# A change to a kernel

A Trainium2 kernel in Tile for eight cores. Each change is traced through the code before it is run; then its result is given, and at the end why.

## The inputs

From the reference program:

~~~python
kernel_name = 'mk_xattn_ffn_d1_seqx_r2_272f84'
~~~

The reference program's inputs, by name, type and shape, before any split over the cores:

~~~text
x: bfloat16 [2, 1024, 2048]
ctx_4096: bfloat16 [2, 2048, 2048]
L0_xattn_x1_scale: bfloat16 [1]
L0_xattn_x1_zp: bfloat16 [1]
L0_xattn_x2_scale: bfloat16 [1]
L0_xattn_x2_zp: bfloat16 [1]
L0_ffn_W_base: bfloat16 [2048, 2048]
L0_ffn_b_base: bfloat16 [2048]
L0_ffn_W_router: bfloat16 [8, 2048]
L0_ffn_lora_A: bfloat16 [8, 16, 2048]
L0_ffn_lora_B: bfloat16 [8, 2048, 16]
~~~

## The kernel

This version passes the check below.

~~~python
from contextlib import ExitStack
import concourse.bass as bass
import concourse.tile as tile
from concourse import mybir
from concourse.masks import make_identity
from concourse.libnrt import PhysicalAddress, get_dma_mask_from_physical, logical_to_physical_core_id
BF = mybir.dt.bfloat16
FP16 = mybir.dt.float16
F32 = mybir.dt.float32
U32 = mybir.dt.uint32
OP = mybir.AluOpType
AF = mybir.ActivationFunctionType
ET = mybir.EngineType
def input_shard_spec():
    return {
        "x": ("core_a", ("core_b", "hbm"), None),
        "ctx_4096": ("core_a", None, None),
        "L0_ffn_lora_A": (None, None, ("core_a", "core_b", "hbm")),
        "L0_ffn_W_router": (None, ("core_a", "core_b", "hbm")),
    }
def kernel(tc, ins, outs):
    nc = tc.nc
    x = ins["x"][:].flatten_outer_dims()
    ctx = ins["ctx_4096"][:].flatten_outer_dims()
    W = ins["L0_ffn_W_base"][:]
    bvec = ins["L0_ffn_b_base"][:]
    Wr = ins["L0_ffn_W_router"][:]
    lA = ins["L0_ffn_lora_A"][:].rearrange("e r d -> (e r) d")
    lB = ins["L0_ffn_lora_B"][:]
    out = outs[0][:].flatten_outer_dims()
    outv = out.rearrange("(r t p) d -> t p r d", r=8, t=2)
    NK = 16
    groups = [list(range(8))]
    def after(a, b):
        tc.add_manual_dep(
            a.ins,
            b.ins.name,
            mybir.DependencyInfo(mybir.DependencyClass.Sync, mybir.DependencyReason.DATA),
            reason="order",
        )
    with (
        tc.sbuf_pool(name="big", bufs=1) as big,
        tc.sbuf_pool(name="sm", bufs=1) as sm,
        tc.psum_pool(name="ps", bufs=8) as psp,
        tc.manual_schedule(engines={ET.PE, ET.DVE, ET.Activation, ET.Pool, ET.SP}),
    ):
        xs = [sm.tile([128, 2048], BF, name=f"xs{t}") for t in range(2)]
        brow = sm.tile([128, 512], BF, name="brow")
        onesb = sm.tile([128, 128], BF, name="onesb")
        nc.vector.memset(onesb[:], 1.0)
        qs = sm.tile([128, 4], BF, name="qs")
        qn = ("L0_xattn_x1_scale", "L0_xattn_x2_scale", "L0_xattn_x1_zp", "L0_xattn_x2_zp")
        for c in range(4):
            (nc.scalar if c % 2 else nc.sync).dma_start(
                out=xs[0][:, 512 * c : 512 * c + 512], in_=x[0:128, 512 * c : 512 * c + 512]
            )
        def load_q(i, eng):
            eng.dma_start(out=qs[:, i : i + 1], in_=ins[qn[i]][:].partition_broadcast(128))
        nc.gpsimd.dma_start(out=brow[0:128:32, :], in_=bvec.rearrange("(a b) -> a b", a=4))
        load_q(0, nc.gpsimd)
        load_q(1, nc.gpsimd)
        load_q(2, nc.scalar)
        ctxs = [big.tile([128, 2, 2048], BF, name=f"ctx{p}") for p in range(8)]
        ctx_loads = []
        def load_ctx(k):
            ctx_loads.append(nc.sync.dma_start(out=ctxs[k // 2][:, k % 2, :], in_=ctx[128 * k : 128 * k + 128, :]))
        load_ctx(0)
        load_q(3, nc.sync)
        nc.sync.dma_start(out=xs[1][:], in_=x[128:256, :])
        pid = nc.sync.partition_id()
        Wn = big.tile([128, 2, 2048], BF, name="Wn")
        def load_w(ob):
            n = 32 if ob else 64
            for i in range(128 // n):
                nc.sync.dma_start(
                    out=Wn[n * i : n * i + n, ob, :], in_=W[bass.ds(pid * n + 1024 * ob + 8 * n * i, n), :]
                )
        lBn = sm.tile([128, 2, 8, 16], BF, name="lBn")
        lAn = sm.tile([128, 256], BF, name="lAn")
        Wrn = sm.tile([8, 256], BF, name="Wrn")
        load_ctx(1)
        load_w(0)
        load_w(1)
        load_ctx(2)
        load_ctx(3)
        lb = [(0, 0), (0, 1), (1, 0), (1, 1), (1, 2), (1, 3)]
        for k in range(4, 10):
            load_ctx(k)
            ob, i = lb[k - 4]
            n = 32 if ob else 64
            nc.sync.dma_start(
                out=lBn[n * i : n * i + n, ob],
                in_=lB[:, bass.ds(pid * n + 1024 * ob + 8 * n * i, n), :].rearrange("e o r -> o e r"),
            )
        nc.sync.dma_start(out=lAn[:], in_=lA)
        nc.sync.dma_start(out=Wrn[:], in_=Wr)
        for k in range(10, NK):
            load_ctx(k)
        bias = sm.tile([128, 2048], BF, name="bias")
        identb = sm.tile([128, 128], BF, name="identb")
        ident16 = sm.tile([128, 128], FP16, name="ident16")
        iota8 = sm.tile([128, 8], F32, name="iota8")
        mhalf = sm.tile([128, 1], F32, name="mhalf")
        sh = sm.tile([128, 4], F32, name="sh")
        st1 = sm.tile([128, 21], F32, name="st1b")
        warm = sm.tile([128, 1], F32, name="warm")
        nc.gpsimd.memset(mhalf[:], -0.5)
        nc.scalar.activation(warm[:], mhalf[:], AF.Identity, bias=mhalf[:], scale=1.0)
        make_identity(nc, ident16[:])
        nc.gpsimd.tensor_copy(identb[:], ident16[:])
        nc.gpsimd.memset(st1[:, 18:19], 512.0)
        for e in range(8):
            nc.gpsimd.memset(iota8[:, e : e + 1], float(e))
        sc = sm.tile([128, 4], F32, name="sc")
        inv = sm.tile([128, 2], F32, name="inv")
        zo = sm.tile([128, 2], F32, name="zo")
        nzo = sm.tile([128, 2], F32, name="nzo")
        s12 = sm.tile([128, 1], F32, name="s12")
        nsz = sm.tile([128, 1], F32, name="nsz")
        ssq = sm.tile([128, 1], F32, name="ssq")
        def scalars():
            nc.vector.tensor_copy(sc[:, 0:2], qs[:, 0:2])
            nc.vector.tensor_scalar(zo[:, 0:1], qs[:, 2:3], 1024.0, None, OP.add)
            nc.vector.reciprocal(inv[:], sc[:, 0:2])
            nc.vector.tensor_scalar(zo[:, 1:2], qs[:, 3:4], 1024.0, None, OP.add)
            nc.vector.tensor_scalar(nzo[:], zo[:], -1.0, None, OP.mult)
            nc.vector.tensor_tensor(s12[:], sc[:, 0:1], sc[:, 1:2], OP.mult)
            nc.vector.tensor_tensor(nsz[:], s12[:], nzo[:, 1:2], OP.mult)
        xqT = [sm.tile([128, NK, 128], FP16, name=f"xqT{t}") for t in range(2)]
        x1 = [sm.tile([128, 2048], F32, name=f"x1_{t}") for t in range(2)]
        xq = [sm.tile([128, 2048], FP16, name=f"xq{t}") for t in range(2)]
        st = [sm.tile([128, 4, 6], F32, name=f"st{t}") for t in range(4)]
        mv = [sm.tile([128, 2], F32, name=f"mv{t}") for t in range(4)]
        ve = [sm.tile([128, 1], F32, name=f"ve{t}") for t in range(4)]
        rs = [sm.tile([128, 1], F32, name=f"rs{t}") for t in range(4)]
        nm = [sm.tile([128, 1], F32, name=f"nm{t}") for t in range(4)]
        B = [sm.tile([128, 1], F32, name=f"B{t}") for t in range(2)]
        def x_bn(t, c):
            dst = st1[:, 6 * c : 6 * c + 6] if t else st[0][:, c, :]
            nc.vector.bn_stats(dst, xs[t][:, 512 * c : 512 * c + 512])
        def x1_part_act():
            src = xs[1][:, 1536:2048]
            junk = x1[1][:, 0:512]
            nc.scalar.activation(sh[:, 0:1], src[:, 0:1], AF.Identity, scale=-1.0)
            nc.scalar.activation(junk, src, AF.Identity, bias=sh[:, 0:1], scale=1.0, accum_out=sh[:, 1:2])
            nc.scalar.activation(junk, src, AF.Square, bias=sh[:, 0:1], scale=1.0, accum_out=sh[:, 2:3])
        def x1_part_stats():
            nc.vector.scalar_tensor_tensor(sh[:, 3:4], sh[:, 1:2], 1.0 / 512, sh[:, 1:2], OP.mult, OP.mult)
            nc.vector.scalar_tensor_tensor(st1[:, 19:20], sh[:, 1:2], 1.0 / 512, sh[:, 0:1], OP.mult, OP.subtract)
            nc.vector.tensor_tensor(st1[:, 20:21], sh[:, 2:3], sh[:, 3:4], OP.subtract)
        def rstd(i):
            nc.vector.bn_aggr(mv[i][:], st1[:] if i == 1 else st[i][:])
            if i < 2:
                nc.vector.tensor_scalar(ve[i][:], mv[i][:, 1:2], 1e-5, ssq[:], OP.add, OP.mult)
            else:
                nc.vector.tensor_scalar(ve[i][:], mv[i][:, 1:2], 1e-5, None, OP.add)
            nc.gpsimd.tensor_tensor(rs[i][:], ve[i][:], mhalf[:], OP.pow)
        def x_b(t):
            nc.vector.scalar_tensor_tensor(B[t][:], mv[t][:, 0:1], rs[t][:], zo[:, 0:1], OP.mult, OP.subtract)
        def x_q(t, k0, n):
            sl = slice(128 * k0, 128 * (k0 + n))
            nc.vector.tensor_scalar(xq[t][:, sl], xs[t][:, sl], rs[t][:], B[t][:], OP.mult, OP.subtract)
            nc.vector.tensor_scalar(xq[t][:, sl], xq[t][:, sl], 1024.0, 1279.0, OP.max, OP.min)
        def tr(src, k0, n):
            pt = psp.tile([128, n, 128], FP16, name="ps", tag="ps")
            for k in range(n):
                nc.tensor.transpose(pt[:, k, :], src[:, 128 * (k0 + k) : 128 * (k0 + k) + 128], ident16[:])
            return pt
        def trh(dst, src, ident, ks):
            for k in ks:
                for h in range(2):
                    p = slice(64 * h, 64 * h + 64)
                    nc.tensor.transpose(dst[h][:, k, :], src[p, 128 * k : 128 * k + 128], ident[p, p])
        def halfbanks(dtype):
            return [psp.tile([128, NK, 64], dtype, name="ps", tag="ps") for _ in range(2)]
        def x_ev(t, k0, n, pt, eng="a"):
            pt = pt[:, :, :]
            if eng == "v":
                nc.vector.tensor_scalar(xqT[t][:, k0 : k0 + n, :], pt, nzo[:, 0:1], None, OP.add)
                return
            nc.scalar.activation(xqT[t][:, k0 : k0 + n, :], pt, AF.Identity, bias=nzo[:, 0:1], scale=1.0)
        def x_tr(t, k0, n, eng="a"):
            x_ev(t, k0, n, tr(xq[t], k0, n), eng)
        rsum = [sm.tile([128, 1], F32, name=f"rsum{t}") for t in range(2)]
        corr = [sm.tile([128, 1], F32, name=f"corr{t}") for t in range(2)]
        def xc_rowsum(t):
            nc.scalar.activation(
                x1[t][:].bitcast(FP16)[:, 0:2048], xq[t][:], AF.Identity, bias=nzo[:, 0:1], scale=1.0, accum_out=rsum[t][:]
            )
        def xc_add(t):
            nc.vector.tensor_tensor(corr[t][:], rsum[t][:], nsz[:], OP.mult)
            if t:
                nc.scalar.activation(x1[t][:], xs[t][:], AF.Identity, bias=corr[t][:], scale=1.0)
            else:
                nc.vector.tensor_scalar(x1[t][:], xs[t][:], corr[t][:], None, OP.add)
        WTm = big.tile([128, 4, 17, 64], BF, name="WTm")
        ATm = sm.tile([128, 2, 136], BF, name="ATm")
        WTa = [big.tile([128, 8, 17 * 64], BF, name=f"WTa{j}") for j in range(4)]
        ATa = sm.tile([128, 8, 2 * 136], BF, name="ATa")
        def w_tr(ob, gs=(0, 1)):
            pts = []
            for g in gs:
                pt = psp.tile([128, 8, 2, 64], BF, name="ps", tag="ps")
                for kk in range(8):
                    k = 8 * g + kk
                    nc.tensor.transpose(
                        pt[:, kk].rearrange("p j i -> p (j i)"), Wn[:, ob, 128 * k : 128 * k + 128], identb[:]
                    )
                pts.append(pt)
            return pts
        def w_ev(ob, g, pt):
            nc.scalar.copy(
                WTm[:, 2 * ob : 2 * ob + 2, 8 * g : 8 * g + 8, :].rearrange("p j k i -> p k j i"), pt[:]
            )
        def prep_lora():
            pt = psp.tile([128, 1024], BF, name="ps", tag="ps")
            for ob in range(2):
                nc.tensor.transpose(
                    pt[:, 128 * ob : 128 * ob + 128], lBn[:, ob].rearrange("p e r -> p (e r)"), identb[:]
                )
            for kk in range(2):
                nc.tensor.transpose(pt[:, 256 + 128 * kk : 384 + 128 * kk], lAn[:, 128 * kk : 128 * kk + 128], identb[:])
                nc.tensor.transpose(
                    pt[:, 512 + 8 * kk : 520 + 8 * kk], Wrn[:, 128 * kk : 128 * kk + 128], identb[0:8, 0:8]
                )
            nc.scalar.copy(WTm[:, :, 16, :], pt[:, 0:256].rearrange("p (j i) -> p j i", j=4))
            nc.scalar.copy(ATm[:, :, 0:128], pt[:, 256:512].rearrange("p (k e) -> p k e", k=2))
            nc.scalar.copy(ATm[:, :, 128:136], pt[:, 512:528].rearrange("p (k e) -> p k e", k=2))
        def cq(k):
            src = ctxs[k // 2][:, k % 2, :]
            return src, src.bitcast(FP16)
        def cq1(k, eng):
            src, q = cq(k)
            for e, sl in eng:
                if e == "a":
                    nc.scalar.activation(q[:, sl], src[:, sl], AF.Identity, bias=zo[:, 1:2], scale=inv[:, 1:2])
                elif e == "p":
                    nc.gpsimd.tensor_scalar(q[:, sl], src[:, sl], inv[:, 1:2], zo[:, 1:2], OP.mult, OP.add)
                else:
                    nc.vector.tensor_scalar(q[:, sl], src[:, sl], inv[:, 1:2], zo[:, 1:2], OP.mult, OP.add)
        lo, hi, al = slice(0, 1024), slice(1024, 2048), slice(0, 2048)
        def cq2(k, sl=al):
            _, q = cq(k)
            nc.vector.tensor_scalar(q[:, sl], q[:, sl], 1024.0, 1279.0, OP.max, OP.min)
        pat = [[], []]
        def mm(t, k, c):
            nc.tensor.matmul(
                pat[t][c][:],
                xqT[t][:, k, :],
                cq(k)[1][:, 512 * c : 512 * c + 512],
                start=(k == 0),
                stop=(k == NK - 1),
            )
        def attn(t, k):
            for c in range(4 - t):
                if k == 0:
                    pat[t].append(psp.tile([128, 512], F32, name="ps", tag="ps"))
                mm(t, k, c)
        pb = [psp.tile([128, 512], F32, name="ps", tag="ps") for _ in range(4)]
        for c in range(4):
            p = slice(32 * c, 32 * c + 1)
            nc.tensor.matmul(pb[c][:], onesb[p, :], brow[p, :], start=True, stop=True)
        for c in range(4):
            nc.scalar.copy(bias[:, 512 * c : 512 * c + 512], pb[c][:])
        pw = psp.tile([128, 512], F32, name="ps", tag="ps")
        def warm_pe(n):
            for i in range(n):
                nc.tensor.matmul(pw[:], xs[0][:, 1024:1152], xs[0][:, 1024:1536], start=True, stop=True)
        warm_pe(8)
        x_bn(0, 0)
        x_bn(0, 1)
        x_bn(0, 2)
        x_bn(0, 3)
        nc.vector.tensor_tensor(ssq[:], qs[:, 0:1], qs[:, 0:1], OP.mult)
        rstd(0)
        scalars()
        cq1(0, [("a", lo), ("p", hi)])
        x_b(0)
        x_q(0, 0, 4)
        p0 = tr(xq[0], 0, 1)
        p1 = tr(xq[0], 1, 3)
        cq2(0, lo)
        x_ev(0, 0, 1, p0, "v")
        x1_part_act()
        x_ev(0, 1, 3, p1)
        cq2(0, hi)
        attn(0, 0)
        x_bn(1, 0)
        x_bn(1, 1)
        x1_part_stats()
        x_bn(1, 2)
        cq1(1, [("a", lo), ("p", hi)])
        w0 = w_tr(0)
        w_ev(0, 0, w0[0])
        w_ev(0, 1, w0[1])
        rstd(1)
        cq2(1, lo)
        cq2(1, hi)
        attn(0, 1)
        x_b(1)
        x_q(1, 0, 4)
        w10 = w_tr(1, [0])
        p0 = tr(xq[1], 0, 1)
        x_ev(1, 0, 1, p0, "v")
        p1 = tr(xq[1], 1, 3)
        x_ev(1, 1, 3, p1, "v")
        w11 = w_tr(1, [1])
        cq1(2, [("v", lo), ("p", hi)])
        cq2(2, lo)
        cq2(2, hi)
        cq1(3, [("v", al)])
        cq2(3)
        x_q(0, 4, 4)
        w_ev(1, 0, w10[0])
        w_ev(1, 1, w11[0])
        attn(1, 0)
        attn(1, 1)
        def quant(g, second=(("a", al),), one=(("p", al),)):
            if one:
                cq1(g, one)
            cq1(g + 1, second)
            if g == 4:
                x_ev(1, 4, 4, p14)
            cq2(g)
            if g == 4:
                x_q(0, 8, 8)
            cq1(g + 2, [("v", al)])
            cq2(g + 1)
            cq2(g + 2)
        attn(0, 2)
        attn(1, 2)
        x_q(1, 4, 4)
        mm(0, 3, 0)
        mm(0, 3, 1)
        p04 = tr(xq[0], 4, 4)
        mm(0, 3, 2)
        mm(0, 3, 3)
        attn(1, 3)
        cq1(4, [("p", lo), ("a", hi)])
        x_ev(0, 4, 4, p04)
        p14 = tr(xq[1], 4, 4)
        quant(4, [("p", hi), ("a", lo)], ())
        stack = ExitStack()
        cc = stack.enter_context(
            tc.collective(replica_groups=groups, shared_outs=[ATa[:], *[w[:] for w in WTa]], sems=5)
        )
        attn(0, 4)
        attn(1, 4)
        x_tr(0, 8, 8)
        x_q(1, 8, 8)
        quant(7)
        attn(0, 5)
        attn(0, 6)
        x_tr(1, 8, 8)
        attn(1, 5)
        xc_rowsum(0)
        quant(10)
        xc_rowsum(1)
        xc_add(0)
        def bdiff(j, a, b):
            n = 64 if j < 2 else 32
            u, v = WTm[:, j, 8 * a : 8 * a + 8, 0:n], WTm[:, j, 8 * b : 8 * b + 8, 0:n]
            nc.gpsimd.tensor_tensor(u, u, v, OP.subtract)
        bdiff(1, 0, 1)
        k1 = 6
        for k in range(7, 13):
            while k1 < 0.75 * k + 0.1:
                attn(1, k1)
                k1 += 1
            attn(0, k)
            if k == 9:
                prep_lora()
                quant(13)
                xc_add(1)
        if True:
            for i, (dst, src) in enumerate(
                [(WTa[1][:], WTm[:, 1].rearrange("p k i -> p (k i)"))]
                + [(ATa[:], ATm[:].rearrange("p a b -> p (a b)"))]
                + [(WTa[j][:], WTm[:, j].rearrange("p k i -> p (k i)")) for j in (2, 3, 0)]
            ):
                if i >= 2:
                    bdiff(*((2, 1, 0), (3, 0, 1), (0, 1, 0))[i - 2])
                inc = cc.remote_dma_broadcast_einops(dst, src, remote_sem=cc.sems[i], repeat="R p f -> S p R f")
                if i == 0:
                    after(cc.last_trigger, ctx_loads[11])
                cc.wait_inc(cc.sems[i], inc, acquire=[dst])
            stack.close()
        xfT = [sm.tile([128, NK, 128], FP16, name=f"xfT{t}", tag=f"xqT{t}") for t in range(2)]
        xf = [sm.tile([128, 2048], FP16, name=f"xf{t}", tag=f"xs{t}") for t in range(2)]
        hwT = [sm.tile([128, 128], BF, name=f"hwT{t}") for t in range(2)]
        def ln2_ev(t, c):
            sl = slice(512 * c, 512 * c + 512)
            nc.vector.scalar_tensor_tensor(x1[t][:, sl], pat[t][c][:], s12[:], x1[t][:, sl], OP.mult, OP.add)
            nc.vector.bn_stats(st[2 + t][:, c, :], x1[t][:, sl])
        def ln2_xf(t):
            nc.vector.scalar_tensor_tensor(nm[2 + t][:], mv[2 + t][:, 0:1], -1.0, rs[2 + t][:], OP.mult, OP.mult)
            nc.vector.tensor_scalar(xf[t][:, 0:1024], x1[t][:, 0:1024], rs[2 + t][:], nm[2 + t][:], OP.mult, OP.add)
            nc.scalar.activation(
                xf[t][:, 1024:2048], x1[t][:, 1024:2048], AF.Identity, bias=nm[2 + t][:], scale=rs[2 + t][:]
            )
        def ln2_tr(t, both_act=False):
            pt = halfbanks(FP16)
            trh(pt, xf[t], ident16, range(NK))
            if both_act:
                nc.scalar.copy(xfT[t][:, :, 0:64], pt[0][:])
            else:
                nc.vector.tensor_copy(xfT[t][:, :, 0:64], pt[0][:])
            nc.scalar.copy(xfT[t][:, :, 64:128], pt[1][:])
        def addbias(t, j=None):
            sl = slice(0, 2048) if j is None else slice(512 * j, 512 * j + 512)
            nc.gpsimd.tensor_tensor(x1[t][:, sl], x1[t][:, sl], bias[:, sl], OP.add)
        ph = [None, None]
        def lora_h(t, ks):
            if 0 in ks:
                ph[t] = psp.tile([128, 136], F32, name="ps", tag="ps")
            for k in ks:
                nc.tensor.matmul(
                    ph[t][:],
                    xfT[t][:, k, :],
                    ATa[:, k // 2, 136 * (k % 2) : 136 * (k % 2) + 136],
                    start=(k == 0),
                    stop=(k == NK - 1),
                )
        def small(n, t, shape, dt=F32):
            return sm.tile(shape, dt, name=f"{n}_{t}")
        hw = [sm.tile([128, 8, 16], BF, name=f"hw{t}") for t in range(2)]
        def router(t, mid=None):
            lg = small("lg", t, [128, 8])
            nc.vector.tensor_copy(lg[:], ph[t][:, 128:136])
            mx = small("mx", t, [128, 8])
            nc.vector.max(mx[:], lg[:])
            ix = small("ix", t, [128, 8], U32)
            d = small("d", t, [128, 1])
            nc.vector.tensor_tensor(d[:], mx[:, 1:2], mx[:, 0:1], OP.subtract)
            e = small("e", t, [128, 1])
            nc.scalar.activation(e[:], d[:], AF.Exp)
            nc.vector.max_index(ix[:], mx[:], lg[:])
            ixf = small("ixf", t, [128, 2])
            nc.vector.tensor_copy(ixf[:], ix[:, 0:2])
            den = small("den", t, [128, 1])
            nc.vector.tensor_scalar(den[:], e[:], 1.0, 0.5, OP.add, OP.mult)
            p0 = small("p0", t, [128, 1])
            nc.vector.reciprocal(p0[:], den[:])
            p1 = small("p1", t, [128, 1])
            nc.vector.tensor_tensor(p1[:], p0[:], e[:], OP.mult)
            if mid:
                mid()
            w0 = small("w0", t, [128, 8])
            nc.vector.tensor_scalar(w0[:], iota8[:], ixf[:, 0:1], p0[:], OP.is_equal, OP.mult)
            w1 = small("w1", t, [128, 8])
            nc.vector.tensor_scalar(w1[:], iota8[:], ixf[:, 1:2], p1[:], OP.is_equal, OP.mult)
            w = small("ws", t, [128, 8])
            nc.vector.tensor_tensor(w[:], w0[:], w1[:], OP.add)
            nc.vector.tensor_tensor(
                hw[t][:],
                ph[t][:, 0:128].rearrange("p (e r) -> p e r", e=8),
                w[:].unsqueeze(2).to_broadcast([128, 8, 16]),
                OP.mult,
            )
        def hw_t(t, copy=nc.scalar.copy):
            pt = psp.tile([128, 128], BF, name="ps", tag="ps")
            nc.tensor.transpose(pt[:], hw[t][:].rearrange("p e r -> p (e r)"), identb[:])
            copy(hwT[t][:], pt[:])
        osb = [sm.tile([128, 2048], BF, name=f"osb{t}", tag=f"xq{t}") for t in range(2)]
        comb = [sm.tile([128, 8, 128], FP16, name="comb0")[:]]
        lo8, hi8 = slice(0, 8), slice(8, 16)
        def acomb(eng, i, a, b, op):
            eng.tensor_tensor(comb[i], xfT[a[0]][:, a[1], :], xfT[b[0]][:, b[1], :], op)
        def wcols(j, k0, n, u=None):
            v = WTa[j][:, :, 64 * k0 : 64 * (k0 + n)]
            if u is None:
                return v
            return v.rearrange("p r (k i) -> p r k i", i=64)[:, :, :, 32 * u : 32 * u + 32]
        def bcomb(eng, dst, a, u=None, k0=0, n=8):
            n = 1 if dst[1] == 2 else n
            o = wcols(dst[0], 8 * dst[1] + k0, n, u)
            eng.tensor_tensor(o, o, wcols(a[0], 8 * a[1] + k0, n, u), OP.add)
        def bank(u=None):
            return psp.tile([128, 512 if u is None else 256], F32, name="ps", tag="ps")
        def wk(j, k, u):
            c = 64 * k if u is None else 64 * k + 32 * u
            return WTa[j][:, :, c : c + (64 if u is None else 32)]
        def prod(ps, lhs, k0, j, h, u=None, ks=range(8), start=True, stop=False):
            for k in ks:
                nc.tensor.matmul(
                    ps[:], lhs[:, k0 + k, :], wk(j, 8 * h + k, u), start=start and k == 0, stop=stop and k == 7
                )
        def lora(ps, t, j, u=None):
            nc.tensor.matmul(ps[:], hwT[t][:], wk(j, 16, u), start=False, stop=True)
        def cols(j, u=None, h=None):
            c, w = (512 * j, 512) if u is None else (512 * j + 256 * u, 256)
            return slice(c, c + w) if h is None else slice(c + 256 * h, c + 256 * h + 256)
        def upd(t, j, src, op, u=None):
            v = x1[t][:, cols(j, u)]
            nc.vector.tensor_tensor(v, v, src[:], op)
        def padd(t, j, src, u=None):
            v = x1[t][:, cols(j, u)]
            nc.gpsimd.tensor_tensor(v, v, src, OP.add)
        def outp(ps, t, j, u=None, h=None):
            sl = cols(j, u, h)
            src = ps[:] if h is None else ps[:, 256 * h : 256 * h + 256]
            nc.vector.tensor_tensor(osb[t][:, sl], src, x1[t][:, sl], OP.add)
        order = [(0, 1280, 256), (0, 512, 512), (0, 1536, 512), (1, 1024, 256)]
        order += [(1, 0, 256), (1, 256, 256), (0, 0, 256), (0, 256, 256), (1, 512, 256), (1, 768, 256)]
        order += [(1, 1280, 256), (0, 1024, 256), (1, 1536, 256), (1, 1792, 256)]
        flat = [c[:].rearrange("p a b -> p (a b)") for c in ctxs]
        recv = []
        n512, room = 0, 4096 * sum(w == 512 for _, _, w in order)
        for t, o, w in order:
            at = room if w == 256 else 4096 * n512
            recv.append(flat[at // 4096][:, at % 4096 : at % 4096 + 8 * w].rearrange("p (r f) -> p r f", r=8))
            if w == 256:
                room += 2048
            else:
                n512 += 1
        def send(cc, i):
            t, o, w = order[i]
            mine = osb[t][:, o : o + w]
            total = 3 * 16 + 4 * 8
            for arm in tc.SwitchCoreId([ET.Pool, ET.SP], n=256):
                rank = arm.logical % 8
                if rank:
                    dst = logical_to_physical_core_id(arm.logical - rank, arm.node_id_4)
                    mask = get_dma_mask_from_physical(arm.pa.phys, dst)
                    pd = PhysicalAddress.from_phys(dst, node_id=arm.node_id_4)
                    cc.remote_dma(
                        recv[i][:, rank, :],
                        mine,
                        remote_sem=cc.sems[i],
                        pid=pd.pnc,
                        routing_id=pd.rid,
                        dma_engine_mask=mask,
                    )
                else:
                    if i == 0:
                        cc.wait_entry_barrier(synchronizes=[recv[0]])
                    own = {0: (1, 0), 1: ()}.get(i, (i,))
                    for t_, o_, w_ in [order[n] for n in own]:
                        nc.sync.dma_start(
                            out=outv[t_][:, 0, o_ : o_ + w_], in_=osb[t_][:, o_ : o_ + w_]
                        )
                    cc.wait_inc(cc.sems[i], total, acquire=[recv[i]])
                    nc.sync.dma_start(out=outv[t][:, 1:8, o : o + w], in_=recv[i][:, 1:8, :])
        def halves(ps, t, j, i):
            for h in range(2):
                outp(ps, t, j, h=h)
                send(cc, i + h)
        while k1 < 12:
            attn(1, k1)
            k1 += 1
        for c in range(4):
            for k in range(13, 16):
                mm(0, k, c)
            ln2_ev(0, c)
        rstd(2)
        ln2_xf(0)
        while k1 < 13:
            attn(1, k1)
            k1 += 1
        for c in range(3):
            for k in range(13, 16):
                mm(1, k, c)
        pat[1].append(psp.tile([128, 512], F32, name="ps", tag="ps"))
        for k in range(NK):
            mm(1, k, 3)
            if k == 11:
                ln2_tr(0)
        pool, dve = nc.gpsimd, nc.vector
        acomb(pool, 0, (0, lo8), (0, hi8), OP.add)
        lora_h(0, range(16))
        m3 = bank()
        prod(m3, xfT[0], 0, 1, 0, stop=True)
        for c in range(4):
            ln2_ev(1, c)
        for j in (1, 2, 3):
            addbias(0, j)
        rstd(3)
        router(0, lambda: ln2_xf(1))
        upd(0, 1, m3, OP.add)
        upd(1, 1, m3, OP.add)
        m5 = bank()
        prod(m5, comb[0], 0, 1, 1)
        g2 = bank(1)
        prod(g2, xfT[0], 0, 2, 0, 1)
        prod(g2, xfT[0], 8, 2, 1, 1, start=False)
        g3 = bank(1)
        prod(g3, xfT[0], 0, 3, 0, 1)
        ln2_tr(1, True)
        hw_t(0, nc.vector.tensor_copy)
        prod(g3, xfT[0], 8, 3, 1, 1, start=False)
        lora(m5, 0, 1)
        lora(g2, 0, 2, 1)
        lora(g3, 0, 3, 1)
        n3 = bank(0)
        prod(n3, xfT[0], 0, 3, 0, 0, stop=True)
        for t in range(2):
            cc2 = sm.tile([128, 2, 8, 128], FP16, name=f"comb12_{t}", tag=f"xs{t}")
            comb += [cc2[:, 0], cc2[:, 1]]
        outp(m5, 0, 1)
        outp(g2, 0, 2, 1)
        outp(g3, 0, 3, 1)
        upd(0, 0, m5, OP.subtract)
        acomb(dve, 1, (1, lo8), (1, hi8), OP.add)
        upd(0, 3, n3, OP.add, 0)
        lora_h(1, range(16))
        n5 = bank(0)
        prod(n5, comb[0], 0, 3, 1, 0)
        lora(n5, 0, 3, 0)
        addbias(1, 2)
        addbias(1, 1)
        acomb(pool, 4, (0, hi8), (1, hi8), OP.subtract)
        stack = ExitStack()
        cc = stack.enter_context(tc.collective(replica_groups=groups, shared_outs=recv, sems=len(order)))
        send(cc, 0)
        acomb(pool, 3, (1, lo8), (0, lo8), OP.subtract)
        send(cc, 1)
        snaps = big.tile([128, 2, 768], F32, name="snap", tag="Wn")
        snap, snap1 = snaps[:, 0, 0:512], snaps[:, 1, 0:512]
        nap, nap1 = snaps[:, 0, 512:768], snaps[:, 1, 512:768]
        n4 = bank(0)
        prod(n4, xfT[1], 8, 2, 1, 0, stop=True)
        def n5_out():
            outp(n5, 0, 3, 0)
        router(1, n5_out)
        nc.scalar.copy(nap, n4[:])
        addbias(1, 0)
        padd(1, 2, nap, 0)
        upd(1, 3, n3, OP.add, 0)
        upd(0, 2, n5, OP.subtract, 0)
        acomb(dve, 2, (0, lo8), (1, hi8), OP.add)
        send(cc, 2)
        padd(0, 2, nap, 0)
        addbias(0, 0)
        n2 = bank(0)
        prod(n2, comb[1], 0, 2, 0, 0)
        m4 = bank()
        prod(m4, xfT[1], 8, 0, 1, ks=range(4))
        hw_t(1)
        prod(m4, xfT[1], 8, 0, 1, ks=range(4, 8), stop=True)
        nc.scalar.copy(snap, m4[:])
        lora(n2, 1, 2, 0)
        bcomb(dve, (1, 1), (0, 0))
        m2 = bank()
        prod(m2, comb[1], 0, 0, 0)
        lora(m2, 1, 0)
        outp(n2, 1, 2, 0)
        padd(1, 0, snap)
        send(cc, 3)
        padd(0, 0, snap)
        bcomb(dve, (0, 1), (1, 1))
        halves(m2, 1, 0, 4)
        bcomb(dve, (1, 2), (0, 2))
        bcomb(dve, (1, 0), (1, 1), k0=0, n=4)
        bcomb(dve, (1, 0), (1, 1), k0=4, n=4)
        bcomb(dve, (3, 2), (2, 2), 0)
        m1 = bank()
        prod(m1, comb[2], 0, 1, 1, stop=True)
        nc.scalar.copy(snap1, m1[:])
        padd(0, 0, snap1)
        padd(1, 1, snap1)
        upd(1, 3, n2, OP.subtract, 0)
        for h in range(2):
            m7 = bank(0)
            for k in range(8):
                nc.tensor.matmul(
                    m7[:], comb[4][:, k, :], wk(0, 8 + k, None)[:, 4 * h : 4 * h + 4], start=k == 0, stop=False
                )
            nc.tensor.matmul(m7[:], hwT[0][:], wk(1, 16, None)[:, 4 * h : 4 * h + 4], start=False, stop=True)
            sl = slice(256 * h, 256 * h + 256)
            dve.tensor_tensor(osb[0][:, sl], m7[:], x1[0][:, sl], OP.add)
            send(cc, 6 + h)
        upd(1, 1, m2, OP.subtract)
        bcomb(dve, (3, 1), (2, 0), 0, 0, 4)
        addbias(1, 3)
        m6 = bank()
        prod(m6, comb[3], 0, 1, 0)
        lora(m6, 1, 1)
        halves(m6, 1, 1, 8)
        bcomb(dve, (3, 1), (2, 0), 0, 4, 4)
        f2 = bank(1)
        prod(f2, xfT[1], 0, 2, 0, 1)
        prod(f2, xfT[1], 8, 2, 1, 1, start=False)
        lora(f2, 1, 2, 1)
        bcomb(dve, (2, 1), (3, 1), 0)
        outp(f2, 1, 2, 1)
        send(cc, 10)
        bcomb(dve, (3, 0), (3, 1), 0)
        n1 = bank(0)
        prod(n1, comb[2], 0, 3, 1, 0, stop=True)
        nc.scalar.copy(nap1, n1[:])
        padd(0, 2, nap1, 0)
        padd(1, 3, nap1, 0)
        n7 = bank(0)
        prod(n7, comb[4], 0, 2, 1, 0)
        lora(n7, 0, 3, 0)
        outp(n7, 0, 2, 0)
        send(cc, 11)
        n6 = bank(0)
        prod(n6, comb[3], 0, 3, 0, 0)
        lora(n6, 1, 3, 0)
        outp(n6, 1, 3, 0)
        send(cc, 12)
        f3 = bank(1)
        prod(f3, xfT[1], 0, 3, 0, 1)
        prod(f3, xfT[1], 8, 3, 1, 1, start=False)
        lora(f3, 1, 3, 1)
        outp(f3, 1, 3, 1)
        send(cc, 13)
        stack.close()
~~~

## The check

Each version is built for the chip and then run in the instruction-level simulator with its race detector on. The run must end, and the outputs must be finite and agree with the reference within bounds. A version can fail by a data race, a semaphore race, a deadlock, NaN or inf, wrong values, a read of memory that it has not written, or a refusal by the build. The simulator fills memory that was never written with NaN and refuses most reads of bytes that still belong to an earlier tile. Tile gives a tile its slot at its first write; tiles of one tag take their slots in the order in which the code first writes them, while other ready work may be reordered; a deadlock over slots is found when the kernel is built.

## Change 1, to the kernel above

~~~diff
--- before.py
+++ after.py
@@ -171,16 +171,25 @@
                 for h in range(2):
                     p = slice(64 * h, 64 * h + 64)
                     nc.tensor.transpose(dst[h][:, k, :], src[p, 128 * k : 128 * k + 128], ident[p, p])
-        def halfbanks(dtype):
-            return [psp.tile([128, NK, 64], dtype, name="ps", tag="ps") for _ in range(2)]
+        def halfbanks(dtype, n=NK):
+            return [psp.tile([128, n, 64], dtype, name="ps", tag="ps") for _ in range(2)]
         def x_ev(t, k0, n, pt, eng="a"):
             pt = pt[:, :, :]
             if eng == "v":
                 nc.vector.tensor_scalar(xqT[t][:, k0 : k0 + n, :], pt, nzo[:, 0:1], None, OP.add)
                 return
             nc.scalar.activation(xqT[t][:, k0 : k0 + n, :], pt, AF.Identity, bias=nzo[:, 0:1], scale=1.0)
-        def x_tr(t, k0, n, eng="a"):
-            x_ev(t, k0, n, tr(xq[t], k0, n), eng)
+        def x_trh(t, k0, n):
+            pt = halfbanks(FP16, n)
+            trh(pt, xq[t][:, 128 * k0 :], ident16, range(n))
+            return pt
+        def x_evh(t, k0, n, pt, eng="aa"):
+            for h in range(2):
+                dst = xqT[t][:, k0 : k0 + n, 64 * h : 64 * h + 64]
+                if eng[h] == "v":
+                    nc.vector.tensor_scalar(dst, pt[h][:], nzo[:, 0:1], None, OP.add)
+                else:
+                    nc.scalar.activation(dst, pt[h][:], AF.Identity, bias=nzo[:, 0:1], scale=1.0)
         rsum = [sm.tile([128, 1], F32, name=f"rsum{t}") for t in range(2)]
         corr = [sm.tile([128, 1], F32, name=f"corr{t}") for t in range(2)]
         def xc_rowsum(t):
@@ -346,12 +355,12 @@
         )
         attn(0, 4)
         attn(1, 4)
-        x_tr(0, 8, 8)
+        x_evh(0, 8, 8, x_trh(0, 8, 8))
         x_q(1, 8, 8)
         quant(7)
         attn(0, 5)
         attn(0, 6)
-        x_tr(1, 8, 8)
+        x_evh(1, 8, 8, x_trh(1, 8, 8))
         attn(1, 5)
         xc_rowsum(0)
         quant(10)
~~~

### Trace

1. Hunks in diff order.
 - `halfbanks(dtype, n=NK)`: the tile becomes `[128, n, 64]`; pool `ps`, tag `"ps"`, `bufs=8`. The existing caller `ln2_tr` still gets n=16.
 - `x_tr` is removed. `x_trh(t, k0, n)` is added: two PSUM tiles filled by `trh` from `xq[t][:, 128 * k0 :]` with `ident16`.
 - `x_evh` is added: two evacuations into `xqT[t][:, k0:k0+n, 64h:64h+64]`, on ScalarE by default.
 - `x_tr(0, 8, 8)` becomes `x_evh(0, 8, 8, x_trh(0, 8, 8))`.
 - `x_tr(1, 8, 8)` becomes `x_evh(1, 8, 8, x_trh(1, 8, 8))`.

2. The default of `halfbanks`. `ln2_tr` calls `halfbanks(FP16)`, so n = 16 and each tile is 16*64*2 = 2048 bytes, unchanged. With n = 8 a tile is 8*64*2 = 1024 bytes, which pads to one bank and takes one slot of the tag. Two 1024-byte halves therefore cost two of eight slots, where `tr(xq[t], 8, 8)` took one tile of 8*128*2 = 2048 bytes, one slot.

3. Does anything still call `x_tr`? The printed uses were the two replaced ones. Attention's other transposes use `tr` plus `x_ev` directly (`p04`, `p14`, `p0`, `p1`). No dangling name.

4. Indices of the source. For t=0, k0=8, `xq[0][:, 1024:]` has 1024 columns. In `trh`, `src[p, 128*k : 128*k+128]` runs k=0 at columns 1024:1152, k=4 at 1536:1664, and k=7 at 1920:2048, the end. The bytes were written by `x_q(0, 8, 8)`, called inside `quant(4)` when `g == 4`. For t=1 they come from `x_q(1, 8, 8)`, before `quant(7)`. Both precede the reads.

5. Shapes and operands of the transposes. The input is 64 partitions by 128 columns, identity `ident16[p, p]` is 64 by 64, and the output `dst[h][:, k, :]` is `[128, 64]`. FP16 output matches FP16 input. Input and identity start at the same partition, 0 or 64, which are permitted row positions. The output has 64 elements per partition, an even run starting at byte 128*k, so the Trainium skill's PSUM page rule on two-byte transposes in aligned pairs is met. Legal.

6. Could the two row tiles collide in PSUM? h=0 uses rows 0-63 of the array and h=1 rows 64-127. The PSUM page forbids different row tiles in one bank at once. `dst[0]` and `dst[1]` are different tiles, hence different banks if both get a slot. The bank question closes, but it depends on two slots being held together.

7. The evacuations. `dst = xqT[t][:, 8:16, 64h:64h+64]` is `[128, 8, 64]`, the same shape as `pt[h][:]`. Rows 64h..64h+63 of the source become columns 64h..64h+63 of the transposed block, so values land where `x_ev` put them. Bias `nzo[:, 0:1]` is per partition and was written in `scalars()`. `eng="aa"` indexes to `"a"` for both. Arithmetic is the same as before.

8. Are two slots free at `x_trh(0, 8, 8)`? Counting the holders of tag `"ps"`:
 - `attn(0, 0)` loops `range(4 - 0)`, so `pat[0]` holds 4 tiles.
 - `attn(1, 0)` loops `range(4 - 1)`, so `pat[1]` holds 3 tiles.
 - These accumulate from `start=(k == 0)` to `stop=(k == NK - 1)` and are read first in `ln2_ev(0, c)` and `ln2_ev(1, c)`, near the end of attention.
 That is 7 slots held through k=15. The fourth `pat[1]` tile is allocated only after the `ln2_ev(0, c)` reads free slots, consistent with an intended budget of 7 plus one working bank.

9. The other tiles at that point: `pb` (4) were read by `nc.scalar.copy` into `bias`; `pw` had its last access in `warm_pe(8)`; `p0` and `p1` of both `xq` tiles were evacuated by `x_ev`; `w0`, `w10`, `w11` were evacuated by `w_ev`; `p04` is read by `x_ev(0, 4, 4, p04)`, `p14` by `x_ev(1, 4, 4, p14)` in `quant(4)`. All can be released. So free slots are 8 - 7 = 1.

10. Trace of the PE stream of `trh` with one free slot. k=0, h=0: the first write of `dst[0]` takes the eighth slot. k=0, h=1: the first write of `dst[1]` needs a ninth. Which tile could release one?
 - `dst[0]`: its release needs the ScalarE read in `x_evh` for h=0. That read covers `pt[0][:]`, all eight k blocks, and so depends on the transposes k=1..7 with h=0. In the code these come after the k=0, h=1 transpose on the same engine.
 - `pat[0][c]`: release needs `ln2_ev(0, c)`, which needs `mm(0, 15, c)`, also later on PE. The moving operands cq(15) aside, `attn(0, 8)` also reads `xqT[0][:, 8, :]`, which `x_evh` itself must write.
 - `pat[1][c]`: release needs `ln2_ev(1, c)`, which needs `mm(1, 15, c)`, later still.
 Every releasing instruction stands behind the waiting one.

11. Could the scheduler escape by running the h=0 transposes for k=1..7 first? The kernel is under `tc.manual_schedule(engines={ET.PE, ...})`, which names PE, so the order on PE is taken as written. The written order is `for k in ks: for h in range(2)`, h innermost, which interleaves the tiles. Evacuating half 0 before half 1's first write is not possible in that order.

12. Does the same shape in `ln2_tr(0)` work? It is called at k == 11 of `mm(1, k, 3)`. By then `ln2_ev(0, c)` released 4 slots and `pat[1]` holds 4, so 8 - 4 = 4 are free and two fit. The pattern is fine there and not here.

13. The second site, `x_trh(1, 8, 8)`, comes after `attn(0, 6)`, still with 7 accumulators held. It has the same shortage, but the first site is met earlier.

14. Weighing. Values, operands, sources and the bank separation all hold. The slot count does not: nine simultaneous tiles against `bufs=8`, with all releases later on PE than the waiting transpose. This is independent of timing, and a slot cycle is found while building, so no run is reached. The forecast is a deadlock at the first write of `dst[1]` in `x_trh(0, 8, 8)`.

Verdict before the run: it deadlocks (chance of passing: 3 in 100).

### Result

The version deadlocked.

~~~text
concourse.bass_interp.DeadlockException: Deadlock detected!
Tile ps_431 (needed by I-433, InstMatmult from kernel.py::173) is waiting for a slot of tag 'ps' (without tag= or offset=, a tile's tag is its name) of pool 'ps' (bufs=8); all of that tag's slots are held by ps_289, ps_291, ps_293, ps_295, ps_373, ps_375, ps_377, ps_430.
If the tiles on a line above must be live at the same time, raise bufs= for their tag or give some of them another tag.
Core 0, ins I-434, InstMatmult from kernel.py::173 deadlocked waiting for instruction I-433, InstMatmult from kernel.py::173 to start in instruction I-434
Core 0, ins I-435, InstMatmult from kernel.py::173 deadlocked waiting for instruction I-433, InstMatmult from kernel.py::173 to start in instruction I-435
Core 0, ins I-438, InstMatmult from kernel.py::173 deadlocked waiting for instruction I-437, InstMatmult from kernels/tile_own_1
~~~

## Trying a fix

Steps 10 and 11 found this: `ps_431` is `dst[1]`, first written by I-433, and `ps_430` is `dst[0]` beside seven accumulators. The printed message is cut. Each half needs its transposes and evacuation before the next half's first write, at both call sites.

~~~diff
--- before.py
+++ after.py
@@ -180,15 +180,18 @@
                 return
             nc.scalar.activation(xqT[t][:, k0 : k0 + n, :], pt, AF.Identity, bias=nzo[:, 0:1], scale=1.0)
-        def x_trh(t, k0, n):
-            pt = halfbanks(FP16, n)
-            trh(pt, xq[t][:, 128 * k0 :], ident16, range(n))
+        def x_trh(t, k0, n, h):
+            pt = psp.tile([128, n, 64], FP16, name="ps", tag="ps")
+            p = slice(64 * h, 64 * h + 64)
+            for k in range(n):
+                nc.tensor.transpose(pt[:, k, :], xq[t][p, 128 * (k0 + k) : 128 * (k0 + k) + 128], ident16[p, p])
             return pt
-        def x_evh(t, k0, n, pt, eng="aa"):
+        def x_evh(t, k0, n, eng="aa"):
             for h in range(2):
+                pt = x_trh(t, k0, n, h)
                 dst = xqT[t][:, k0 : k0 + n, 64 * h : 64 * h + 64]
                 if eng[h] == "v":
-                    nc.vector.tensor_scalar(dst, pt[h][:], nzo[:, 0:1], None, OP.add)
+                    nc.vector.tensor_scalar(dst, pt[:], nzo[:, 0:1], None, OP.add)
                 else:
-                    nc.scalar.activation(dst, pt[h][:], AF.Identity, bias=nzo[:, 0:1], scale=1.0)
+                    nc.scalar.activation(dst, pt[:], AF.Identity, bias=nzo[:, 0:1], scale=1.0)
         rsum = [sm.tile([128, 1], F32, name=f"rsum{t}") for t in range(2)]
         corr = [sm.tile([128, 1], F32, name=f"corr{t}") for t in range(2)]
@@ -356,10 +359,10 @@
         attn(0, 4)
         attn(1, 4)
-        x_evh(0, 8, 8, x_trh(0, 8, 8))
+        x_evh(0, 8, 8)
         x_q(1, 8, 8)
         quant(7)
         attn(0, 5)
         attn(0, 6)
-        x_evh(1, 8, 8, x_trh(1, 8, 8))
+        x_evh(1, 8, 8)
         attn(1, 5)
         xc_rowsum(0)
~~~

The peak is seven accumulators plus one half, eight slots. The second half waits only for ScalarE's read of the first, which depends on transposes already ahead of it on PE, so no cycle remains. Both row tiles may use the same bank, but the slot handover orders them through that read. Indices and values stay as traced. The remaining risk is a later fault that the build never reached; it looks small. Chance of passing: 92 in 100.

The patched version passed the check.

The run confirms that one half at a time fits beside the accumulators at both call sites; the patched version was not run on a chip. The patch cures the fault. With one slot free the added order is needed, and it gives up having both halves in PSUM at once, and so the alternation of the two row tiles: the second half's transposes wait for the first's evacuation. No caller passes the parameter `n` of `halfbanks` any more, so it could go.

## Why change 1 failed

The rule is `bufs=8` of the tag `"ps"`: a tile's first write waits until a slot is free, and if none is, some held slot must be released without needing work that itself waits for that write, for example by data, by the order in which the code first writes the tag's tiles or, where `tc.manual_schedule` names the engine, by standing behind it on the same engine. The limit comes from the code and the message. Before the change, `x_tr` filled one tile at each site, 8 with the open accumulators, and its evacuation needed no other tile's first write.

On a chip. The build stops while the instructions are being ordered, so no program exists and nothing reaches a chip.

The trace in hindsight. The forecast was right. Steps 8 and 10 decided it and hold: seven accumulators, one slot free, and every release behind the second half's first write. I-434 and I-435 waiting for I-433 agree with the blocked PE order of step 10. Step 11 rested on an inference about what `tc.manual_schedule` does with PE order; the printed code does not define it, though the result agrees. Step 13's shortage at `x_trh(1, 8, 8)` was not reached in the failing version; the patched version mends that site too, so no run shows it alone. Step 12's claim that `ln2_tr(0)` fits was not reached by the failing build; the patched version, which leaves that call as it was, passed with it.

To carry over. When a change splits one PSUM tile into two that are filled alternately, count the slots held by open accumulators at that call. If both halves fit, the alternation is safe, as in `ln2_tr(0)`; if only one fits, check that a slot is released without work issued behind the second half's first write.
